# A change to a kernel

A Trainium2 kernel in raw Bass. Each change is traced through the code before it is run; then its result is given, and at the end why.

## The inputs

From the reference program:

~~~python
kernel_name = 'mk_sandwich_d1_jaxref_r4_6669b2'
~~~

The reference program's inputs, by name, type and shape:

~~~text
L0_attn_x: float32 [8, 512, 256]
L0_attn_w_q: float32 [256, 1024]
L0_attn_w_kv: float32 [256, 2048]
L0_attn_w_out: float32 [1024, 256]
L0_attn_b_out: float32 [256]
L0_attn_scale: float32 [1, 16, 1, 1]
L0_ffn_w1_w: float32 [1024, 256]
L0_ffn_w1_s: float32 [1024]
L0_ffn_w2_w: float32 [1024, 256]
L0_ffn_w2_s: float32 [1024]
L0_ffn_h1_w: float32 [1024, 1024]
L0_ffn_h1_s: float32 [1024]
L0_ffn_h2_w: float32 [1024, 1024]
L0_ffn_h2_s: float32 [1024]
L0_ffn_w3_w: float32 [256, 1024]
L0_ffn_w3_s: float32 [256]
~~~

## The kernel

This version passes the check below. Parts that the changes do not touch are left out, as marked.

~~~python
import concourse.bass as bass
from concourse import mybir
from contextlib import ExitStack
import numpy as np
B, S, D, H, DH = 8, 512, 256, 16, 64
HP = H // 2
NT = S // 128
HID = 1024
KH = HID // 128
EPS = 1e-5
TINY = 1e-24
TOP = 80.0
NG = B * H
NP = B * HP
NQ = B * 4
NU = 2 * NG
SLOTS = NU + 13
HEAD = NU - 7
f32, f32r, i32 = mybir.dt.float32, mybir.dt.float32r, mybir.dt.int32
ALU, ACT, AX = mybir.AluOpType, mybir.ActivationFunctionType, mybir.AxisListType
class Queue:
    def __init__(self, engine, sems):
        self.e, self.sems, self.seen = engine, sems, {}
    def wait_ge(self, name, value):
        if value > self.seen.get(name, 0):
            self.e.wait_ge(self.sems[name], value)
            self.seen[name] = value
class Semaphores(dict):
    def __init__(self, nc, ctx):
        super().__init__()
        self.nc, self.ctx = nc, ctx
    def __missing__(self, name):
        self[name] = self.ctx.enter_context(self.nc.semaphore("s_" + name))
        return self[name]
WPOS = {0: 1, 1: 2, 2: 3, 3: 4, 7: 5, 4: 6, 5: 7, 6: 8}
WQ = {0: 2, 1: 4, 2: 7, 3: 8}
WO_ALL = 12
def slot(i):
    g, c = divmod(i, 2)
    b, h = divmod(g, H)
    live = i < NU
    nb, nq = (b, h // 4 + 1) if h < 12 else (b + 1, 0)
    return g, c, b, h, i % 8, live, nb, nq, live and nb < B
def quad_of(i):
    n = (i - 15) // 8
    return n if i % 8 == 7 and 0 <= n < NQ else None
def bank_plan():
    order = [("x", 0), ("x", 1)] + [("qk", t) for t in range(NT)]
    order += [("v", 0), ("Tk", 0), ("Tq", 0), ("v", 1)]
    for i in range(SLOTS):
        g, c, b, h, r, live, nb, nq, more = slot(i)
        if more and r < 4:
            order.append(("qk", (nb * 4 + nq) * NT + r))
        if live and r in (0, 1):
            order.append(("Tk" if r == 0 else "Tq", i // 4 + 1))
        if more and r in (4, 5):
            order.append(("v", 2 * (nb * 4 + nq) + r - 4))
        if more and r == 6:
            order += [("Tk", i // 4 + 1), ("Tq", i // 4 + 1)]
        if quad_of(i) is not None:
            order += [("y", 2 * quad_of(i)), ("y", 2 * quad_of(i) + 1)]
        if b + 1 < B and i % 32 in (22, 23):
            order.append(("x", 2 * (b + 1) + i % 32 - 22))
        if i == HEAD + 9:
            order += [("x3", 0), ("x3", 1)]
    for b in range(1, B):
        order += [("x3", 2 * b), ("x3", 2 * b + 1)]
    plan, last, n = {}, {}, 0
    for user in order:
        bank = user[1] % 2 if user[0] == "x3" else n % 3
        n += user[0] != "x3"
        plan[user] = bank, last.get(bank)
        last[bank] = user
    return plan
PLAN = bank_plan()
def wait_bank(q, user):
    bank, before = PLAN[user]
    if before is not None:
        kind, n = before
        if kind == "x":
            q.wait_ge("xh", n + 1)
            q.wait_ge("xl", n + 1)
        elif kind == "qk":
            q.wait_ge("qkn", n + 1)
        elif kind == "v":
            q.wait_ge("vh", 2 * (n + 1))
            q.wait_ge("vl", 2 * (n + 1))
        elif kind == "Tq":
            q.wait_ge("thq", n + 1)
            q.wait_ge("tlq", n + 1)
        elif kind == "Tk":
            q.wait_ge("thk", n + 1)
            q.wait_ge("tlk", n + 1)
        elif kind == "y":
            q.wait_ge("yb", n + 1)
        elif kind == "x3":
            q.wait_ge("xh3", n + 1)
            q.wait_ge("xl3", n + 1)
    return bank
def free1(q):
    q.wait_ge("v", 4 * 4 * B)
    q.wait_ge("Tq", NP)
    q.wait_ge("Tk", NP)
    q.wait_ge("ssum", NQ * NT)
    q.wait_ge("xn", NT * B)
def free2(q):
    q.wait_ge("pv", NU)
    q.wait_ge("ph", NU)
    q.wait_ge("pl", NU)
def free3(q):
    q.wait_ge("out", 2 * NQ)
    q.wait_ge("on", 2 * NP)
    q.wait_ge("nl", NP)
def free4(q):
    q.wait_ge("x1", 16 * B)
    q.wait_ge("x1r", NT * B)
def free_for_piece(q, n):
    (free1 if n < 12 else free2 if n < 18 else free3 if n < 20 else free4)(q)
FIRST = {0: 0, 1: 4, 2: 12, 3: 20}
COUNT = {0: 4, 1: 8, 2: 8, 3: 2}
PIECES = 22
def layer_of(n):
    return 0 if n < 4 else 1 if n < 12 else 2 if n < 20 else 3
# ... lines 124 to 137 left out
STEP = piece_steps()
MS = ((0, 1), (2,), (3,), (4,), (5,), (6,), (7,))
def grp(b, n, m):
    return 32 * b + (2 * m + 2 if n == 0 else 8 + 8 * n + m + 1)
def hcount(b, n, m):
    return 24 * b + 8 * n + m + 1
def wait_low(q, layer):
    last = FIRST[layer] + COUNT[layer] - 1
    for n in range(max(0, last - 2), last + 1):
        q.wait_ge(f"plo{n % 3}", 16 * (n // 3 + 1))
def wait_last(q, b, n):
    if n == 0:
        q.wait_ge("w3", NT * b)
    else:
        q.wait_ge("grp", grp(b, n - 1, KH - 1))
def sync_program(q, M):
    e, S = q.e, q.sems
    stage = M.stage
    def load_x(b):
        if b:
            q.wait_ge("xT", 2 * b)
        e.dma_start(M.xt[:, :, :], M.x[b]).then_inc(S["x"], 16)
    def load_wo(k):
        if k >= 2:
            q.wait_ge("wh", 9 + k - 2)
            q.wait_ge("wl", 9 + k - 2)
        e.dma_start(M.ostage[k % 2], M.wout[:, 2 * k:2 * k + 2, :]).then_inc(S[f"wldo{k}"], 16)
    def stack(n, j, odd):
        g = 2 * n + odd
        own, other = slice(64 * odd, 64 * odd + 64), slice(64 - 64 * odd, 128 - 64 * odd)
        to = (M.KS if j else M.QS)[:, g % 3, :].bitcast(f32)
        high, low = (M.th[own, j, :].bitcast(f32), (M.tlk if j else M.tlq)[own, :].bitcast(f32))
        q.wait_ge("thk" if j else "thq", n + 1)
        if g >= 3:
            q.wait_ge("s", 2 * (g - 2))
        e.dma_start(to[own, :], high).then_inc(S[f"k{n % 2}{j}{odd}0"], 16)
        if j == 0:
            e.dma_start(to[other, :], high).then_inc(S[f"k{n % 2}{j}{odd}1"], 16)
        q.wait_ge("tlk" if j else "tlq", n + 1)
        if j:
            e.dma_start(to[other, :], low).then_inc(S[f"k{n % 2}{j}{odd}1"], 16)
        else:
            e.dma_start(M.TZ[own, odd, n % 2, :].bitcast(f32), low).then_inc(S[f"k{n % 2}{j}{odd}2"], 16)
    def take_sums(g):
        n, odd = divmod(g, 2)
        row, to = slice(64 - odd, 65 - odd), slice(64 * odd, 64 * odd + 64)
        q.wait_ge("ev", g + 1)
        q.wait_ge("rp", n - 1)
        e.dma_start(M.Dp[to, n % 2, :], M.Ev[row, g % 4, :].rearrange("p (a b) -> p a b", b=8)
                    ).then_inc(S[f"dp{n % 2}{odd}"], 16)
    def store_rec(n):
        q.wait_ge("rp", n + 1)
        e.dma_start(M.rows[n], M.Rp[:, n % 2, :]).then_inc(S[f"rw{n % 2}"], 16)
    def spread_rec(n):
        q.wait_ge(f"rw{n % 2}", 16 * (n // 2 + 1))
        q.wait_ge("on", 2 * (n - 1))
        for odd in range(2):
            row = M.rows[n, 64 * odd:64 * odd + 64, :].rearrange("a b -> (a b)")
            e.dma_start(M.Rb[64 * odd:64 * odd + 64, n % 2, :], row.unsqueeze(0).to_broadcast([64, 512])
                        ).then_inc(S[f"rb{n % 2}{odd}"], 16)
    def load_xr(b):
        q.wait_ge("x1", 16 * b)
        q.wait_ge("wh", WO_ALL)
        q.wait_ge("wl", WO_ALL)
        e.dma_start(M.xr[:, :, :], M.x[b]).then_inc(S["xr"], 16)
    def store_x1(b):
        q.wait_ge("x1r", NT * b + NT)
        e.dma_start(M.x1[b], M.xr[:, :, :]).then_inc(S["x1"], 16)
# ... lines 206 to 223 left out
    def load_xv(b):
        if b >= 2:
            q.wait_ge(f"store{b % 2}", 16 * (b // 2))
        q.wait_ge("x1", 16 * (b + 1))
        free1(q)
        e.dma_start(M.xv[:, b % 2, :, :], M.x1[b]).then_inc(S[f"x1{b % 2}"], 16)
# ... lines 230 to 258 left out
        e.dma_start(stage[n], M.wqkv[:, n % 2, n // 2, :]).then_inc(S[f"wld{n}"], 16)
    for k in range(2):
        load_wo(k)
    for j in (1, 0):
        for odd in (0, 1):
            stack(0, j, odd)
    for i in range(SLOTS):
        g, c, b, h, r, live, nb, nq, more = slot(i)
        i32_, pb, n = i % 32, i // 32 - 1, i // 4 + 1
        if i in (5, 6):
            load_wo(i - 3)
        if i % 2 == 0 and 0 <= i // 2 - 2 < NG:
            take_sums(i // 2 - 2)
        if i % 4 == 0 and 0 <= i // 4 - 2 < NP:
            spread_rec(i // 4 - 2)
        if live and r == 0:
            stack(n, 1, 0)
        if live and r == 1:
            stack(n, 1, 1)
            stack(n, 0, 0)
        if live and r == 2:
            stack(n, 0, 1)
        if more and r == 6:
            for odd in (0, 1):
                stack(n, 1, odd)
            for odd in (0, 1):
                stack(n, 0, odd)
        if i % 4 == 3 and 0 <= i // 4 - 1 < NP:
            store_rec(i // 4 - 1)
        if i - NU == 10:
# ... lines 289 to 319 left out
def pool_program(q, M):
    e, S = q.e, q.sems
    e.memset(M.ident[:, :], 0.0).then_inc(S["c0"])
    e.memset(M.half[:, :], -0.5).then_inc(S["c0"])
    e.memset(M.TZ[:, :, :, :].bitcast(f32), 0.0).then_inc(S["tz"])
    for part, value in enumerate((1.0, 0.0)):
        e.memset(M.V[:, :, part, 64:65].bitcast(f32), value).then_inc(S["vc"])
    q.wait_ge("c0", 2)
    e.affine_select(out=M.ident[:, :], in_=M.ident[:, :], compare_op=ALU.not_equal, fill=1.0, base=0,
                    pattern=[[-1, 128]], channel_multiplier=1).then_inc(S["c1"])
    def norm_root(b):
        q.wait_ge("ve", b + 1)
        e.tensor_tensor(M.rd[:, :], M.ve[:, :], M.half[:, 0:NT], ALU.pow).then_inc(S["rd"])
    def head_root(u):
        ss, rs, qd = M.ss[:, u % 2, :], M.rs[:, u % 2, :], (u // NT) % 4
        q.wait_ge("ssum", u + 1)
        e.tensor_scalar_max(ss, ss, TINY).then_inc(S["smax"])
        q.wait_ge("smax", u + 1)
        q.wait_ge("qkn", u - 1)
        e.tensor_tensor(rs, ss, M.half[:, :], ALU.pow).then_inc(S["rs"])
        q.wait_ge("rs", u + 1)
        q.wait_ge("eq", 3)
        e.tensor_tensor(rs, rs, M.eq[:, qd, :, :, :].rearrange("p b c d -> p (b c d)"), ALU.mult).then_inc(S["rq"])
    def o_high(n):
        q.wait_ge("on", 2 * n + 2)
        q.wait_ge("out", 2 * (n // 2) - 2)
        e.tensor_copy(M.nh[:, n % 2, :], M.on[:, n % 2, :]).then_inc(S["nh"])
    def out_root(b):
        q.wait_ge("ve2", b + 1)
        e.tensor_tensor(M.rd2[:, :], M.ve2[:, :], M.half[:, 0:NT], ALU.pow).then_inc(S["rd2"])
    def split_piece(n):
        if n >= PIECES:
            return
        v, f = M.piece_views(n)
        q.wait_ge("fh", n + 1)
        e.tensor_tensor(v, v, f.bitcast(f32), ALU.subtract).then_inc(S["fl"])
    def flag(n):
        layer = layer_of(n)
        if 0 <= n < PIECES and n + 1 == FIRST[layer] + COUNT[layer]:
            q.wait_ge("tot", layer + 1)
            e.partition_all_reduce(M.flag[:, layer:layer + 1], M.tot[:, layer:layer + 1], 128,
                                   bass.bass_isa.ReduceOp.add).then_inc(S["flag"])
    def norm_root3(b):
        q.wait_ge("ve3", b + 1)
        e.tensor_tensor(M.rd[:, :], M.ve[:, :], M.half[:, 0:NT], ALU.pow).then_inc(S["rd3"])
    def out_root4(b):
        q.wait_ge("ve4", b + 1)
        e.tensor_tensor(M.rd2[:, :], M.ve2[:, :], M.half[:, 0:NT], ALU.pow).then_inc(S["rd4"])
    def store(b):
        q.wait_ge("x2", NT * b + NT)
        e.dma_start(M.out[b], M.xv[:, b % 2, :, :]).then_inc(S[f"store{b % 2}"], 16)
    norm_root(0)
    for t in range(NT):
        head_root(t)
    for i in range(SLOTS):
        g, c, b, h, r, live, nb, nq, more = slot(i)
        i32_, pb = i % 32, i // 32 - 1
        if more and r < 4:
            head_root((nb * 4 + nq) * NT + r)
        if i % 4 == 1 and 0 <= i // 4 - 2 < NP:
            o_high(i // 4 - 2)
        if i - NU == 8:
            out_root(B - 1)
        if 0 <= pb < B - 1 and i32_ == 9:
            out_root(pb)
        if b + 1 < B and i32_ == 16:
            norm_root(b + 1)
        if ("slot", i) in STEP:
            flag(STEP["slot", i] - 1)
# ... lines 389 to 408 left out
def act_program(q, M):
    e, S = q.e, q.sems
# ... lines 411 to 414 left out
    def x_high(b, k):
        bank = PLAN["x", 2 * b + k][0]
        q.wait_ge("xT", 2 * b + k + 1)
        q.wait_ge("v", 16 * b)
        e.activation(M.xh[:, k, :], M.G[bank][:, :], ACT.Copy).then_inc(S["xh"])
    def split_w(n):
        qd, k = divmod(n, 2)
        q.wait_ge(f"wld{n}", 16)
        e.activation(M.wh[:, k, qd, :], M.stage[n], ACT.Copy).then_inc(S["wh"])
    def split_wo(k):
        q.wait_ge(f"wldo{k}", 16)
        e.activation(M.oh[:, 2 * k:2 * k + 2, :], M.ostage[k % 2], ACT.Copy).then_inc(S["wh"])
    def square(u):
        bank = PLAN["qk", u][0]
        q.wait_ge("qk", u + 1)
        q.wait_ge("ssum", u)
        e.activation(M.sq[:, :], M.G[bank][:, :], ACT.Square).then_inc(S["sq"])
    def v_high(n):
        bank = PLAN["v", n][0]
        q.wait_ge("v", 2 * n + 2)
        q.wait_ge("pv", 8 * (n // 2 - 1))
        for src, hi, lo in M.v_move(bank, n):
            e.activation(hi, src, ACT.Copy).then_inc(S["vh"])
    def turn_high(n, j):
        bank = PLAN["Tk" if j else "Tq", n][0]
        q.wait_ge("Tk" if j else "Tq", n + 1)
        wait_stacked(q, n - 1, j)
        e.activation(M.th[:, j, :], M.G[bank][:, :], ACT.Copy).then_inc(S["thk" if j else "thq"])
    def exp(i):
        q.wait_ge("s", i + 1)
        q.wait_ge("sh", 2)
        q.wait_ge("pl", i - 1)
        q.wait_ge("wl", WPOS[1])
        h = (i // 2) % H
        e.activation(M.P[:, i % 2, :], M.SB[i % 2][:, :], ACT.Exp, bias=M.sh[:, h:h + 1]).then_inc(S["exp"])
    def p_high(u):
        q.wait_ge("exp", u + 1)
        q.wait_ge("pv", u - 2)
        e.activation(M.Ph[:, u % 3, :], M.P[:, u % 2, :], ACT.Copy).then_inc(S["ph"])
    def evacuate(g):
        q.wait_ge("pv", 2 * g + 2)
        q.wait_ge("on", 2 * (g // 2 - 1))
        q.wait_ge("wl", WPOS[6])
        e.activation(M.Ev[:, g % 4, :], M.OB[:, :], ACT.Copy).then_inc(S["ev"])
    def split_piece(n):
        if n >= PIECES:
# ... lines 461 to 465 left out
    def x3_high(b):
        for k in range(2):
            bank = PLAN["x3", 2 * b + k][0]
            q.wait_ge("xT3", 2 * b + k + 1)
            if b:
                q.wait_ge("grp", grp(b - 1, 0, KH - 1))
            free2(q)
            e.activation(M.xh3[:, k, :], M.TB[bank][:, :], ACT.Copy).then_inc(S["xh3"])
    def gate(b, n, m):
        u = m % 2
        q.wait_ge("grp", grp(b, n, m))
        q.wait_ge("cst", 64)
        if n == 0:
            q.wait_ge("ed", 8 * b + m - 1)
            free2(q)
            e.activation(M.gg[:, u, :], M.FB[(2 * m) % 4][:, :], ACT.Silu,
                         scale=M.sc["s1"][:, m:m + 1]).then_inc(S["ea"])
        else:
            q.wait_ge("hl", hcount(b, n, m) - 2)
            e.activation(M.hr[:, u, :], M.FB[m % 4][:, :], ACT.Gelu,
                         scale=M.sc["t1" if n == 1 else "t2"][:, m:m + 1]).then_inc(S["ea"])
    def high0(b, m):
        q.wait_ge("ed", 8 * b + m + 1)
        q.wait_ge("w3", NT * b)
        (free3 if b % 2 else free2)(q)
        e.activation(M.hh[b % 2][:, m, :], M.hr[:, m % 2, :], ACT.Copy).then_inc(S["hh0"])
    x_high(0, 0)
    x_high(0, 1)
# ... lines 494 to 500 left out
    turn_high(0, 0)
    split_w(3)
    v_high(1)
    split_w(7)
    for i in range(SLOTS):
        g, c, b, h, r, live, nb, nq, more = slot(i)
        i32_, n = i % 32, i // 4 + 1
        if live:
            exp(i)
            p_high(i)
# ... lines 511 to 513 left out
            split_w(4 + i)
        if i in (5, 6, 12, 13):
            split_wo(i - 5 if i < 7 else i - 10)
        if more and r < 4:
            square((nb * 4 + nq) * NT + r)
        if live and r in (0, 1):
            turn_high(n, 1 - r)
        if more and r in (4, 5):
            v_high(2 * (nb * 4 + nq) + r - 4)
        if more and r == 6:
            turn_high(n, 1)
            turn_high(n, 0)
        if b + 1 < B and i32_ in (22, 23):
            x_high(b + 1, i32_ - 22)
        if HEAD + 11 <= i < HEAD + 18:
            for m in MS[i - HEAD - 11]:
                gate(0, 0, m)
# ... lines 531 to 550 left out
            x3_high(b + 1)
            q.wait_ge("pre", b)
            e.activation(M.pre[:, :], M.sc["s1"][:, 0:1], ACT.Silu).then_inc(S["pre"])
def wait_stacked(q, n, j):
    if n >= 0:
        for odd in range(2):
            for part in range(2 if j else 3):
                q.wait_ge(f"k{n % 2}{j}{odd}{part}", 16 * (n // 2 + 1))
def vector_program(q, M):
    e, S = q.e, q.sems
    e.memset(M.eq[:, :, :, :, :].rearrange("p a b c d -> p (a b c d)"), 1.0).then_inc(S["eq"])
# ... lines 562 to 569 left out
    def stats(src, t, st, mv, name, n):
        e.bn_stats(st[:, t, :], src).then_inc(S[name + "a"])
        q.wait_ge(name + "a", n)
        e.bn_aggr(mv[:, t, :], st[:, t, :]).then_inc(S[name + "b"])
    def ln1(b, t):
        q.wait_ge("x", 16 * (b + 1))
        q.wait_ge("xn", NT * b)
        stats(M.xt[:, t, :], t, M.st, M.mv, "ln1", NT * b + t + 1)
        if t == NT - 1:
            q.wait_ge("ln1b", NT * b + NT)
            e.tensor_scalar_add(M.ve[:, :], M.mv[:, :, 1], EPS).then_inc(S["ve"])
    def ln1b(b, t):
        q.wait_ge("rd", b + 1)
        e.tensor_scalar(M.xt[:, t, :], M.xt[:, t, :], M.mv[:, t, 0:1], M.rd[:, t:t + 1],
                        ALU.subtract, ALU.mult).then_inc(S["xn"])
    def x_low(b, k):
        bank = PLAN["x", 2 * b + k][0]
        q.wait_ge("xh", 2 * b + k + 1)
        q.wait_ge("v", 16 * b)
        e.tensor_tensor(M.xl[:, k, :], M.G[bank][:, :], M.xh[:, k, :].bitcast(f32), ALU.subtract).then_inc(S["xl"])
    def split_w(n):
        qd, k = divmod(n, 2)
        q.wait_ge("wh", WPOS[n])
        e.tensor_tensor(M.wl[:, k, qd, :], M.stage[n], M.wh[:, k, qd, :].bitcast(f32),
                        ALU.subtract).then_inc(S["wl"])
    def split_wo(k):
        o = slice(2 * k, 2 * k + 2)
        q.wait_ge("wh", 9 + k)
        e.tensor_tensor(M.ol[:, o, :], M.ostage[k % 2], M.oh[:, o, :].bitcast(f32), ALU.subtract).then_inc(S["wl"])
    def head_sums(u):
        q.wait_ge("sq", u + 1)
        q.wait_ge("rs", u - 1)
        e.reduce_sum(M.ss[:, u % 2, :], M.sq[:, :].rearrange("p (h d) -> p h d", d=DH), AX.X).then_inc(S["ssum"])
    def head_scale(u):
        Q, t = divmod(u, NT)
        bank = PLAN["qk", u][0]
        r = M.rs[:, u % 2, :].unsqueeze(2).to_broadcast([128, 8, DH])
        q.wait_ge("rq", u + 1)
        q.wait_ge("Tq", 2 * Q - 2)
        q.wait_ge("Tk", 2 * Q - 2)
        e.tensor_tensor(M.qk[:, Q % 2, t, :].rearrange("p (h d) -> p h d", d=DH),
                        M.G[bank][:, :].rearrange("p (h d) -> p h d", d=DH), r, ALU.mult).then_inc(S["qkn"])
    def v_low(n):
        bank = PLAN["v", n][0]
        q.wait_ge("vh", 2 * n + 2)
        q.wait_ge("pv", 8 * (n // 2 - 1))
        for src, hi, lo in M.v_move(bank, n):
            e.tensor_tensor(lo, src, hi.bitcast(f32), ALU.subtract).then_inc(S["vl"])
    def turn_low(n, j):
        bank = PLAN["Tk" if j else "Tq", n][0]
        q.wait_ge("thk" if j else "thq", n + 1)
        wait_stacked(q, n - 1, j)
        e.tensor_tensor((M.tlk if j else M.tlq)[:, :], M.G[bank][:, :], M.th[:, j, :].bitcast(f32), ALU.subtract
                        ).then_inc(S["tlk" if j else "tlq"])
    def p_low(u):
        q.wait_ge("ph", u + 1)
        q.wait_ge("pv", u - 2)
        e.tensor_tensor(M.Pl[:, u % 3, :], M.P[:, u % 2, :], M.Ph[:, u % 3, :].bitcast(f32),
                        ALU.subtract).then_inc(S["pl"])
    def invert(n):
        for odd in range(2):
            q.wait_ge(f"dp{n % 2}{odd}", 16 * (n // 2 + 1))
        if n >= 2:
            q.wait_ge(f"rw{n % 2}", 16 * (n // 2))
        e.reciprocal(M.Rp[:, n % 2, :], M.Dp[:, n % 2, :]).then_inc(S["rp"])
    def normal(n):
        q.wait_ge("nl", n - 1)
        for odd in range(2):
            own = slice(64 * odd, 64 * odd + 64)
            q.wait_ge(f"rb{n % 2}{odd}", 16 * (n // 2 + 1))
            q.wait_ge("ev", 2 * n + odd + 1)
            e.tensor_tensor(M.on[own, n % 2, :], M.Ev[own, (2 * n + odd) % 4, :], M.Rb[own, n % 2, :],
                            ALU.mult).then_inc(S["on"])
    def o_low(n):
        q.wait_ge("nh", n + 1)
        q.wait_ge("out", 2 * (n // 2) - 2)
        e.tensor_tensor(M.nl[:, n % 2, :], M.on[:, n % 2, :], M.nh[:, n % 2, :].bitcast(f32),
                        ALU.subtract).then_inc(S["nl"])
    def add_part(Q, half):
        n = 2 * Q + half
        y = M.y[:, 2 * half:2 * half + 2, :]
# ... lines 651 to 664 left out
    def finish2(b, t):
        q.wait_ge("rd2", b + 1)
        e.tensor_scalar(M.y[:, t, :], M.y[:, t, :], M.mv2[:, t, 0:1], M.rd2[:, t:t + 1],
                        ALU.subtract, ALU.mult).then_inc(S["yn"])
        q.wait_ge("yn", NT * b + t + 1)
        q.wait_ge("xr", 16 * (b + 1))
        e.tensor_tensor(M.xr[:, t, :], M.xr[:, t, :], M.y[:, t, :], ALU.add).then_inc(S["x1r"])
# ... lines 672 to 702 left out
    def gate(b, m):
        u = m % 2
        q.wait_ge("grp", grp(b, 0, m))
        q.wait_ge("ea", hcount(b, 0, m))
        q.wait_ge("hl", hcount(b, 0, m) - 2)
        e.scalar_tensor_tensor(out=M.hr[:, u, :], in0=M.FB[(2 * m + 1) % 4][:, :], scalar=M.sc["s2"][:, m:m + 1],
                               in1=M.gg[:, u, :], op0=ALU.mult, op1=ALU.mult).then_inc(S["ed"])
# ... lines 710 to 757 left out
    turn_low(0, 0)
    split_w(3)
    v_low(1)
    split_w(7)
    scales = {}
    for i in range(SLOTS):
        g, c, b, h, r, live, nb, nq, more = slot(i)
        i32_, pb, tail, n = i % 32, i // 32 - 1, i - NU, i // 4 + 1
        if 0 <= i - 1 < NU:
            p_low(i - 1)
# ... lines 768 to 772 left out
            o_low(n - 3)
        if i % 4 == 3 and 0 <= n - 2 < NP:
            invert(n - 2)
        if i in scales:
            head_scale(scales.pop(i))
        if more and r < 4:
            scales[i + 1] = (nb * 4 + nq) * NT + r
            head_sums(scales[i + 1])
        if live and r in (0, 1):
            turn_low(n, 1 - r)
        if more and r in (4, 5):
            v_low(2 * (nb * 4 + nq) + r - 4)
        if more and r == 6:
            turn_low(n, 1)
            turn_low(n, 0)
        if i % 4 == 1 and 0 <= n - 3 < NP:
            normal(n - 3)
        if quad_of(i) is not None:
# ... lines 791 to 802 left out
            if i32_ in (11, 12, 13, 14):
                finish2(pb, i32_ - 11)
        if b + 1 < B:
            if i32_ in (13, 14, 15, 16):
                ln1(b + 1, i32_ - 13)
            if i32_ in (18, 19, 20, 21):
                ln1b(b + 1, i32_ - 18)
            if i32_ in (22, 23):
                x_low(b + 1, i32_ - 22)
        if HEAD + 11 <= i < HEAD + 18:
            for m in MS[i - HEAD - 11]:
                gate(0, m)
# ... lines 815 to 858 left out
def tensor_program(q, M):
    e, S = q.e, q.sems
    def x_turn(b, k):
        bank = wait_bank(q, ("x", 2 * b + k))
        q.wait_ge("xn", NT * b + NT)
        q.wait_ge("c1", 1)
        for t in range(NT):
            d = e.transpose(M.G[bank][:, t * 128:(t + 1) * 128], M.xt[:, t, k * 128:(k + 1) * 128], M.ident[:, :])
        d.then_inc(S["xT"])
    def project(t, qd, c0, c1, ps):
        xs = slice(t * 128, (t + 1) * 128)
        for k in range(2):
            todo = ((M.xh, M.wh), (M.xl, M.wh), (M.xh, M.wl))
            for n, (l, r) in enumerate(todo):
                d = e.matmul(ps, l[:, k, xs], r[:, k, qd, c0:c1], start=k == 0 and n == 0, stop=k == 1 and n == 2,
                             skip_group_check=True)
        return d
    def qk_tile(b, qd, t):
        u = (b * 4 + qd) * NT + t
        bank = wait_bank(q, ("qk", u))
        q.wait_ge("xh", 2 * b + 2)
        q.wait_ge("xl", 2 * b + 2)
        q.wait_ge("wh", WQ[qd])
        q.wait_ge("wl", WQ[qd])
        project(t, qd, 0, 512, M.G[bank][:, :]).then_inc(S["qk"])
    def v_tiles(b, qd, half):
        n = 2 * (b * 4 + qd) + half
        bank = wait_bank(q, ("v", n))
        q.wait_ge("xh", 2 * b + 2)
        q.wait_ge("xl", 2 * b + 2)
        for t in (2 * half, 2 * half + 1):
            o = (t % 2) * 256
            project(t, qd, 512, 768, M.G[bank][:, o:o + 256]).then_inc(S["v"])
    def turn(n, j):
        bank = wait_bank(q, ("Tk" if j else "Tq", n))
        q.wait_ge("qkn", NT * (n // 2 + 1))
        o = (n % 2) * 256 + j * 128
        for t in range(NT):
            d = e.transpose(M.G[bank][:, t * 128:(t + 1) * 128], M.qk[:, (n // 2) % 2, t, o:o + 128],
                            M.ident[:, :])
        d.then_inc(S["Tk" if j else "Tq"])
    def scores(i):
        g, c = divmod(i, 2)
        n, odd = g // 2, g % 2
        for j in range(2):
            for part in range(2 if j else 3):
                q.wait_ge(f"k{n % 2}{j}{odd}{part}", 16 * (n // 2 + 1))
        q.wait_ge("tz", 1)
        q.wait_ge("exp", i - 1)
        for j in range(2):
            ps, js = M.SB[i % 2][:, j * 512:j * 512 + 512], slice((2 * c + j) * 128, (2 * c + j + 1) * 128)
            e.matmul(ps, M.KS[:, g % 3, js], M.QS[:, g % 3, :], start=True, stop=False)
            d = e.matmul(ps, M.KS[:, g % 3, js], M.TZ[:, odd, n % 2, :], start=False, stop=True)
        d.then_inc(S["s"])
    def values(u):
        g, c = divmod(u, 2)
        Q = g // 4
        q.wait_ge("ph", u + 1)
        q.wait_ge("pl", u + 1)
        q.wait_ge("vc", 2)
        q.wait_ge("vh", 4 * Q + 4)
        q.wait_ge("vl", 4 * Q + 4)
        q.wait_ge("ev", g)
        for j in range(2):
            jt = 2 * c + j
            both, low = M.v_operands(Q, jt, g % 4)
            for m, (v, p) in enumerate(((both, M.Ph), (both, M.Pl), (low, M.Ph))):
                d = e.matmul(M.OB[:, :], v, p[:, u % 3, j * 512:(j + 1) * 512], start=jt == 0 and m == 0,
                             stop=jt == 3 and m == 2)
        d.then_inc(S["pv"])
    def outp(Q, half):
        bank = wait_bank(q, ("y", 2 * Q + half))
        q.wait_ge("nl", 2 * Q + 2)
        q.wait_ge("wh", WO_ALL)
        q.wait_ge("wl", WO_ALL)
        for t in (2 * half, 2 * half + 1):
            ts = slice(t * 128, (t + 1) * 128)
            ps = M.G[bank][:, (t % 2) * 256:(t % 2) * 256 + 256]
            for p in range(2):
                for m, (l, r) in enumerate(((M.nh, M.oh), (M.nl, M.oh), (M.nh, M.ol))):
                    d = e.matmul(ps, l[:, p, ts], r[:, 2 * (Q % 4) + p, :], start=p == 0 and m == 0,
                                 stop=p == 1 and m == 2, skip_group_check=True)
        d.then_inc(S["out"])
    def turn3(b):
        for k in range(2):
            bank = wait_bank(q, ("x3", 2 * b + k))
            q.wait_ge("xn3", NT * b + NT)
            for t in range(NT):
                d = e.transpose(M.TB[bank][:, t * 128:(t + 1) * 128], M.xn[:, t, k * 128:(k + 1) * 128],
                                M.ident[:, :])
            d.then_inc(S["xT3"])
# ... lines 950 to 987 left out
        ps = M.FB[m % 4][:, :]
# ... lines 989 to 1039 left out
    x_turn(0, 0)
    x_turn(0, 1)
    for t in range(NT):
        qk_tile(0, 0, t)
    v_tiles(0, 0, 0)
    turn(0, 1)
    turn(0, 0)
    v_tiles(0, 0, 1)
    for i in range(SLOTS):
        g, c, b, h, r, live, nb, nq, more = slot(i)
        i32_, n = i % 32, i // 4 + 1
        if live:
            scores(i)
        if 0 <= i - 2 < NU:
            values(i - 2)
        if more and r < 4:
            qk_tile(nb, nq, r)
        if live and r in (0, 1):
            turn(n, 1 - r)
        if more and r in (4, 5):
            v_tiles(nb, nq, r - 4)
        if more and r == 6:
            turn(n, 1)
            turn(n, 0)
        if quad_of(i) is not None:
            outp(quad_of(i), 0)
            outp(quad_of(i), 1)
        if b + 1 < B and i32_ in (22, 23):
            x_turn(b + 1, i32_ - 22)
        if i == HEAD + 9:
            turn3(0)
        if HEAD + 11 <= i < HEAD + 18:
# ... lines 1072 to 1086 left out
    def v_operands(self, Q, jt, k):
        at, odd = 8 * (Q % 2) + 2 * jt + k // 2, k % 2
        return self.V[:, at, 0, odd:odd + 128], self.V[:, at, 1, odd:odd + 128]
    def piece_views(self, n):
        flat = self.stg[:, n % 3, :]
        return (flat.rearrange("p (a b) -> p a b", a=4) if layer_of(n) == 3 else flat), self.pieces[n][1]
def attention_memory(M, sb):
    M.wh = sb("wh", [128, 2, 4, 768], f32r)
    M.wl = sb("wl", [128, 2, 4, 768], f32r)
    M.xt = sb("xt", [128, NT, 256], f32)
    M.xh = sb("xh", [128, 2, 512], f32r)
    M.xl = sb("xl", [128, 2, 512], f32r)
    M.qk = sb("qk", [128, 2, NT, 512], f32)
    M.sq = sb("sq", [128, 512], f32)
    M.V = sb("V", [128, 2 * NT * 2, 2, 129], f32r)
    M.th = sb("th", [128, 2, 512], f32r)
    M.tlq = sb("tlq", [128, 512], f32r)
    M.tlk = sb("tlk", [128, 512], f32r)
    M.KS = sb("KS", [128, 3, 512], f32r)
    M.QS = sb("QS", [128, 3, 512], f32r)
    M.TZ = sb("TZ", [128, 2, 2, 512], f32r)
    M.P = sb("P", [128, 2, 1024], f32)
    M.Ph = sb("Ph", [128, 3, 1024], f32r)
    M.Pl = sb("Pl", [128, 3, 1024], f32r)
    work = sb("work", [128, 8, 512], f32)
    M.Ev, M.Rb, M.on = work[:, 0:4, :], work[:, 4:6, :], work[:, 6:8, :]
    M.nh = sb("nh", [128, 2, 512], f32r)
    M.nl = sb("nl", [128, 2, 512], f32r)
    M.oh = sb("oh", [128, HP, 256], f32r)
    M.ol = sb("ol", [128, HP, 256], f32r)
    M.y = sb("y", [128, NT, 256], f32)
    M.xr = sb("xr", [128, NT, 256], f32)
    M.bb = sb("bb", [128, 256], f32)
    M.es = sb("es", [128, H], f32)
    M.sh = sb("sh", [128, H], f32)
    M.eq = sb("eq", [128, 4, 2, 2, 2], f32)
    M.ss = sb("ss", [128, 2, 8], f32)
    M.rs = sb("rs", [128, 2, 8], f32)
    M.Dp = sb("Dp", [128, 2, 8], f32)
    M.Rp = sb("Rp", [128, 2, 8], f32)
    flat = work[:, :, :].rearrange("p a b -> p (a b)")
    M.stage = ([M.P[:, i, 0:768] for i in range(2)] + [flat[:, i * 768:(i + 1) * 768] for i in range(5)]
               + [M.y[:, :, :].rearrange("p a b -> p (a b)")[:, 0:768]])
    M.ostage = [M.xr[:, 0:2, :], M.xr[:, 2:4, :]]
def feed_forward_memory(M, sb):
    M.f1 = sb("f1", [128, 2, HID], f32r)
    M.f2 = sb("f2", [128, 2, HID], f32r)
    M.f3 = sb("f3", [128, KH, HID], f32r)
    M.stg = sb("stg", [128, 3, 1024], f32)
    M.xv = sb("xv", [128, 2, NT, D], f32)
    M.xn = sb("xn", [128, NT, D], f32)
    M.junk = sb("junk", [128, 1024], mybir.dt.uint8)
    M.xh3 = sb("xh2", [128, 2, 512], f32r)
    M.xl3 = sb("xl2", [128, 2, 512], f32r)
    M.gg = sb("gg", [128, 2, 512], f32)
    M.hr = sb("hr", [128, 2, 512], f32)
    hh0 = sb("hh0", [128, KH, 512], f32r)
    hl0 = sb("hl0", [128, KH, 512], f32r)
    M.R = sb("R", [128, 2, 1024], f32r)
    M.f4 = sb("f4", [128, KH, HID], f32r)
    hh1 = sb("hh1", [128, KH, 512], f32r)
    hl1 = sb("hl1", [128, KH, 512], f32r)
    M.f5 = sb("f5", [128, KH, D], f32r)
    M.yf = sb("yf", [128, NT, D], f32)
    M.s3b = sb("s3b", [128, D], f32)
    M.hh, M.hl = (hh0, hh1), (hl0, hl1)
def build(nc, x, wqkv, wout, bout, scale, w1, w2, h1, h2, w3, s1, s2, t1, t2, s3, out):
    M = Memory()
    M.x, M.wqkv, M.wout, M.bout, M.scale, M.s3, M.out = x, wqkv, wout, bout, scale, s3, out
    M.rows = nc.dram_tensor("rows", (NP, 128, 8), f32, kind="Internal").ap()
    M.x1 = nc.dram_tensor("x1", (B, 128, NT, 256), f32, kind="Internal").ap()
    M.low12, M.low3, M.low4, M.low5 = (
        nc.dram_tensor("low%d" % i, s, f32, kind="Internal").ap() for i, s in enumerate((
            (128, KH, 4, 128), (128, KH, KH, 128), (128, KH, KH, 128), (128, KH, D))))
    with ExitStack() as ctx:
        sems = Semaphores(nc, ctx)
        def on(stack):
            return lambda name, shape, dt: stack.enter_context(nc.sbuf_tensor(name, shape, dt))
        M.SB = [ctx.enter_context(nc.psum_tensor(f"pair{i}", [128, 1024], f32)) for i in range(2)]
        M.G = [ctx.enter_context(nc.psum_tensor(f"bank{i}", [128, 512], f32)) for i in range(3)]
        M.OB = ctx.enter_context(nc.psum_tensor("bank3", [128, 512], f32))
        M.FB = [M.SB[i][:, j * 512:j * 512 + 512] for i in range(2) for j in range(2)]
        M.TB, M.WB = M.G[0:2], [M.G[2], M.OB]
        sb = on(ctx)
        M.ident, M.half = sb("ident", [128, 128], f32), sb("half", [128, 8], f32)
        M.cnt, M.tot = sb("cnt", [128, 32], f32), sb("tot", [128, 4], f32)
        M.flag, M.pre = sb("flag", [128, 4], f32), sb("pre", [128, 1], f32)
        M.sc = {n: sb("c" + n, [128, KH], f32) for n in ("s1", "s2", "t1", "t2")}
        M.constants = [(n, M.sc[n][:, :], a) for n, a in (("s1", s1), ("s2", s2), ("t1", t1), ("t2", t2))]
        M.st, M.mv = sb("st3", [128, NT, 6], f32), sb("mv3", [128, NT, 2], f32)
        M.ve, M.rd = sb("ve3", [128, NT], f32), sb("rd3", [128, NT], f32)
        M.st2, M.mv2 = sb("st4", [128, NT, 6], f32), sb("mv4", [128, NT, 2], f32)
        M.ve2, M.rd2 = sb("ve4", [128, NT], f32), sb("rd4", [128, NT], f32)
# ... lines 1180 to 1183 left out
        M.pieces = []
# ... lines 1185 to 1187 left out
        for w, f, low in ((h1, M.f3, M.low3), (h2, M.f4, M.low4)):
# ... lines 1189 to 1195 left out
            def _(e):
                sync_program(Queue(e, sems), M)
            @block.gpsimd
            def _(e):
                pool_program(Queue(e, sems), M)
            @block.scalar
            def _(e):
                act_program(Queue(e, sems), M)
            @block.vector
            def _(e):
                vector_program(Queue(e, sems), M)
            @block.tensor
            def _(e):
                tensor_program(Queue(e, sems), M)
def kernel(**inputs):
    import concourse.bacc as bacc
    from concourse.bass_utils import run_bass_kernel_spmd as run
    def c(a):
        return np.ascontiguousarray(a)
# ... lines 1215 to 1218 left out
    qk = np.stack([wq, wk], axis=3).reshape(D, 4, 512)
    wqkv = np.concatenate([qk, wv], axis=2).reshape(2, 128, 4, 768).transpose(1, 0, 2, 3)
    def rows(w):
        return c(w.reshape(-1, 128, w.shape[1]).transpose(1, 0, 2))
    def cols(v):
        return c(v.reshape(-1, 128).T)
# ... lines 1225 to 1237 left out
    args = [nc.dram_tensor("in_" + k, a.shape, mybir.dt.from_np(a.dtype), kind="ExternalInput").ap()
            for k, a in arrays.items()]
    o = nc.dram_tensor("out_0", (B, 128, NT, D), mybir.dt.float32, kind="ExternalOutput").ap()
# ... lines 1241 to 1245 left out
~~~

## The check

Each version is built for the chip and then run in the instruction-level simulator with its race detector on. The run must end, and the outputs must be finite and agree with the reference within bounds. A version can fail by a data race, a semaphore race, a deadlock, NaN or inf, wrong values, a read of memory that it has not written, or a refusal by the build. The simulator fills memory that was never written with NaN and refuses most reads of bytes that still belong to an earlier tile.

## Change 1, to the kernel above

~~~diff
--- before.py
+++ after.py
@@ -37,30 +37,33 @@
 WO_ALL = 12
 def slot(i):
     g, c = divmod(i, 2)
-    b, h = divmod(g, H)
-    live = i < NU
-    nb, nq = (b, h // 4 + 1) if h < 12 else (b + 1, 0)
-    return g, c, b, h, i % 8, live, nb, nq, live and nb < B
+    return g, c, g // H, i % 8, i < NU
+def tiles_of(i):
+    todo = {6: [(i // 8 + 2, 0)], 0: [(i // 8 + 1, 1)], 1: [(i // 8 + 1, 2)], 2: [(i // 8 + 1, 3)]}.get(i % 8, [])
+    return [NT * Q + t for Q, t in todo if Q < NQ]
+def values_of(i):
+    Q = i // 8 + 1
+    return 2 * Q + i % 8 - 3 if i % 8 in (3, 4) and Q < NQ else None
+def pair_of(i):
+    n = 2 * (i // 8) + {0: 1, 5: 2}.get(i % 8, NP)
+    return n if n < NP else None
 def quad_of(i):
     n = (i - 15) // 8
     return n if i % 8 == 7 and 0 <= n < NQ else None
 def bank_plan():
     order = [("x", 0), ("x", 1)] + [("qk", t) for t in range(NT)]
-    order += [("v", 0), ("Tk", 0), ("Tq", 0), ("v", 1)]
+    order += [("v", 0), ("Tk", 0), ("Tq", 0), ("v", 1), ("qk", NT)]
     for i in range(SLOTS):
-        g, c, b, h, r, live, nb, nq, more = slot(i)
-        if more and r < 4:
-            order.append(("qk", (nb * 4 + nq) * NT + r))
-        if live and r in (0, 1):
-            order.append(("Tk" if r == 0 else "Tq", i // 4 + 1))
-        if more and r in (4, 5):
-            order.append(("v", 2 * (nb * 4 + nq) + r - 4))
-        if more and r == 6:
-            order += [("Tk", i // 4 + 1), ("Tq", i // 4 + 1)]
+        g, c, b, r, live = slot(i)
+        order += [("qk", u) for u in tiles_of(i)]
+        if values_of(i) is not None:
+            order.append(("v", values_of(i)))
+        if pair_of(i) is not None:
+            order += [("Tk", pair_of(i)), ("Tq", pair_of(i))]
         if quad_of(i) is not None:
             order += [("y", 2 * quad_of(i)), ("y", 2 * quad_of(i) + 1)]
-        if b + 1 < B and i % 32 in (22, 23):
-            order.append(("x", 2 * (b + 1) + i % 32 - 22))
+        if b + 1 < B and i % 32 in (20, 21):
+            order.append(("x", 2 * (b + 1) + i % 32 - 20))
         if i == HEAD + 9:
             order += [("x3", 0), ("x3", 1)]
     for b in range(1, B):
@@ -162,22 +165,15 @@
             q.wait_ge("wh", 9 + k - 2)
             q.wait_ge("wl", 9 + k - 2)
         e.dma_start(M.ostage[k % 2], M.wout[:, 2 * k:2 * k + 2, :]).then_inc(S[f"wldo{k}"], 16)
-    def stack(n, j, odd):
-        g = 2 * n + odd
-        own, other = slice(64 * odd, 64 * odd + 64), slice(64 - 64 * odd, 128 - 64 * odd)
-        to = (M.KS if j else M.QS)[:, g % 3, :].bitcast(f32)
-        high, low = (M.th[own, j, :].bitcast(f32), (M.tlk if j else M.tlq)[own, :].bitcast(f32))
-        q.wait_ge("thk" if j else "thq", n + 1)
+    def stack(n, odd):
+        g, own = 2 * n + odd, slice(64 * odd, 64 * odd + 64)
+        to = M.stack[:, g % 3, :, :].bitcast(f32)
+        for name in ("thk", "thq", "tlk", "tlq"):
+            q.wait_ge(name, n + 1)
         if g >= 3:
             q.wait_ge("s", 2 * (g - 2))
-        e.dma_start(to[own, :], high).then_inc(S[f"k{n % 2}{j}{odd}0"], 16)
-        if j == 0:
-            e.dma_start(to[other, :], high).then_inc(S[f"k{n % 2}{j}{odd}1"], 16)
-        q.wait_ge("tlk" if j else "tlq", n + 1)
-        if j:
-            e.dma_start(to[other, :], low).then_inc(S[f"k{n % 2}{j}{odd}1"], 16)
-        else:
-            e.dma_start(M.TZ[own, odd, n % 2, :].bitcast(f32), low).then_inc(S[f"k{n % 2}{j}{odd}2"], 16)
+        e.dma_start(to[0:64, :, :], M.turned[own, 1:4, :].bitcast(f32)).then_inc(S[f"k{n % 2}{odd}0"], 16)
+        e.dma_start(to[64:128, 0:2, :], M.turned[own, 0:3:2, :].bitcast(f32)).then_inc(S[f"k{n % 2}{odd}1"], 16)
     def take_sums(g):
         n, odd = divmod(g, 2)
         row, to = slice(64 - odd, 65 - odd), slice(64 * odd, 64 * odd + 64)
@@ -191,10 +187,8 @@
     def spread_rec(n):
         q.wait_ge(f"rw{n % 2}", 16 * (n // 2 + 1))
         q.wait_ge("on", 2 * (n - 1))
-        for odd in range(2):
-            row = M.rows[n, 64 * odd:64 * odd + 64, :].rearrange("a b -> (a b)")
-            e.dma_start(M.Rb[64 * odd:64 * odd + 64, n % 2, :], row.unsqueeze(0).to_broadcast([64, 512])
-                        ).then_inc(S[f"rb{n % 2}{odd}"], 16)
+        row = M.rows[n].rearrange("(o a) b -> o (a b)", o=2).unsqueeze(1).to_broadcast([2, 64, 512])
+        e.dma_start(M.Rb[:, n % 2, :], row).then_inc(S[f"rb{n % 2}"], 16)
     def load_xr(b):
         q.wait_ge("x1", 16 * b)
         q.wait_ge("wh", WO_ALL)
@@ -259,30 +253,21 @@
         e.dma_start(stage[n], M.wqkv[:, n % 2, n // 2, :]).then_inc(S[f"wld{n}"], 16)
     for k in range(2):
         load_wo(k)
-    for j in (1, 0):
-        for odd in (0, 1):
-            stack(0, j, odd)
+    for odd in (0, 1):
+        stack(0, odd)
     for i in range(SLOTS):
-        g, c, b, h, r, live, nb, nq, more = slot(i)
-        i32_, pb, n = i % 32, i // 32 - 1, i // 4 + 1
+        g, c, b, r, live = slot(i)
+        i32_, pb = i % 32, i // 32 - 1
         if i in (5, 6):
             load_wo(i - 3)
         if i % 2 == 0 and 0 <= i // 2 - 2 < NG:
             take_sums(i // 2 - 2)
         if i % 4 == 0 and 0 <= i // 4 - 2 < NP:
             spread_rec(i // 4 - 2)
-        if live and r == 0:
-            stack(n, 1, 0)
-        if live and r == 1:
-            stack(n, 1, 1)
-            stack(n, 0, 0)
-        if live and r == 2:
-            stack(n, 0, 1)
-        if more and r == 6:
-            for odd in (0, 1):
-                stack(n, 1, odd)
-            for odd in (0, 1):
-                stack(n, 0, odd)
+        if pair_of(i) is not None:
+            stack(pair_of(i), 0)
+        if i and pair_of(i - 1) is not None:
+            stack(pair_of(i - 1), 1)
         if i % 4 == 3 and 0 <= i // 4 - 1 < NP:
             store_rec(i // 4 - 1)
         if i - NU == 10:
@@ -321,12 +306,15 @@
     e, S = q.e, q.sems
     e.memset(M.ident[:, :], 0.0).then_inc(S["c0"])
     e.memset(M.half[:, :], -0.5).then_inc(S["c0"])
-    e.memset(M.TZ[:, :, :, :].bitcast(f32), 0.0).then_inc(S["tz"])
     for part, value in enumerate((1.0, 0.0)):
         e.memset(M.V[:, :, part, 64:65].bitcast(f32), value).then_inc(S["vc"])
     q.wait_ge("c0", 2)
     e.affine_select(out=M.ident[:, :], in_=M.ident[:, :], compare_op=ALU.not_equal, fill=1.0, base=0,
                     pattern=[[-1, 128]], channel_multiplier=1).then_inc(S["c1"])
+    q.wait_ge("vc", 2)
+    q.wait_ge("c1", 1)
+    e.memset(M.stack[64:128, :, 2, :].bitcast(f32), 0.0).then_inc(S["tz"])
+    q.wait_ge("tz", 1)
     def norm_root(b):
         q.wait_ge("ve", b + 1)
         e.tensor_tensor(M.rd[:, :], M.ve[:, :], M.half[:, 0:NT], ALU.pow).then_inc(S["rd"])
@@ -369,20 +357,20 @@
         q.wait_ge("x2", NT * b + NT)
         e.dma_start(M.out[b], M.xv[:, b % 2, :, :]).then_inc(S[f"store{b % 2}"], 16)
     norm_root(0)
-    for t in range(NT):
+    for t in range(NT + 1):
         head_root(t)
     for i in range(SLOTS):
-        g, c, b, h, r, live, nb, nq, more = slot(i)
+        g, c, b, r, live = slot(i)
         i32_, pb = i % 32, i // 32 - 1
-        if more and r < 4:
-            head_root((nb * 4 + nq) * NT + r)
+        for u in tiles_of(i):
+            head_root(u)
         if i % 4 == 1 and 0 <= i // 4 - 2 < NP:
             o_high(i // 4 - 2)
         if i - NU == 8:
             out_root(B - 1)
         if 0 <= pb < B - 1 and i32_ == 9:
             out_root(pb)
-        if b + 1 < B and i32_ == 16:
+        if b + 1 < B and i32_ == 13:
             norm_root(b + 1)
         if ("slot", i) in STEP:
             flag(STEP["slot", i] - 1)
@@ -438,8 +426,8 @@
     def turn_high(n, j):
         bank = PLAN["Tk" if j else "Tq", n][0]
         q.wait_ge("Tk" if j else "Tq", n + 1)
-        wait_stacked(q, n - 1, j)
-        e.activation(M.th[:, j, :], M.G[bank][:, :], ACT.Copy).then_inc(S["thk" if j else "thq"])
+        wait_stacked(q, n - 1)
+        e.activation(M.turned[:, 1 if j else 2, :], M.G[bank][:, :], ACT.Copy).then_inc(S["thk" if j else "thq"])
     def exp(i):
         q.wait_ge("s", i + 1)
         q.wait_ge("sh", 2)
@@ -501,10 +489,10 @@
     turn_high(0, 0)
     split_w(3)
     v_high(1)
+    square(NT)
     split_w(7)
     for i in range(SLOTS):
-        g, c, b, h, r, live, nb, nq, more = slot(i)
-        i32_, n = i % 32, i // 4 + 1
+        g, c, b, r, live = slot(i)
         if live:
             exp(i)
             p_high(i)
@@ -514,17 +502,15 @@
             split_w(4 + i)
         if i in (5, 6, 12, 13):
             split_wo(i - 5 if i < 7 else i - 10)
-        if more and r < 4:
-            square((nb * 4 + nq) * NT + r)
-        if live and r in (0, 1):
-            turn_high(n, 1 - r)
-        if more and r in (4, 5):
-            v_high(2 * (nb * 4 + nq) + r - 4)
-        if more and r == 6:
-            turn_high(n, 1)
-            turn_high(n, 0)
-        if b + 1 < B and i32_ in (22, 23):
-            x_high(b + 1, i32_ - 22)
+        for u in tiles_of(i):
+            square(u)
+        if values_of(i) is not None:
+            v_high(values_of(i))
+        if pair_of(i) is not None:
+            turn_high(pair_of(i), 1)
+            turn_high(pair_of(i), 0)
+        if b + 1 < B and i % 32 in (20, 21):
+            x_high(b + 1, i % 32 - 20)
         if HEAD + 11 <= i < HEAD + 18:
             for m in MS[i - HEAD - 11]:
                 gate(0, 0, m)
@@ -551,11 +537,11 @@
             x3_high(b + 1)
             q.wait_ge("pre", b)
             e.activation(M.pre[:, :], M.sc["s1"][:, 0:1], ACT.Silu).then_inc(S["pre"])
-def wait_stacked(q, n, j):
+def wait_stacked(q, n):
     if n >= 0:
         for odd in range(2):
-            for part in range(2 if j else 3):
-                q.wait_ge(f"k{n % 2}{j}{odd}{part}", 16 * (n // 2 + 1))
+            for part in range(2):
+                q.wait_ge(f"k{n % 2}{odd}{part}", 16 * (n // 2 + 1))
 def vector_program(q, M):
     e, S = q.e, q.sems
     e.memset(M.eq[:, :, :, :, :].rearrange("p a b c d -> p (a b c d)"), 1.0).then_inc(S["eq"])
@@ -618,8 +604,9 @@
     def turn_low(n, j):
         bank = PLAN["Tk" if j else "Tq", n][0]
         q.wait_ge("thk" if j else "thq", n + 1)
-        wait_stacked(q, n - 1, j)
-        e.tensor_tensor((M.tlk if j else M.tlq)[:, :], M.G[bank][:, :], M.th[:, j, :].bitcast(f32), ALU.subtract
+        wait_stacked(q, n - 1)
+        high, low = (1, 0) if j else (2, 3)
+        e.tensor_tensor(M.turned[:, low, :], M.G[bank][:, :], M.turned[:, high, :].bitcast(f32), ALU.subtract
                         ).then_inc(S["tlk" if j else "tlq"])
     def p_low(u):
         q.wait_ge("ph", u + 1)
@@ -636,7 +623,7 @@
         q.wait_ge("nl", n - 1)
         for odd in range(2):
             own = slice(64 * odd, 64 * odd + 64)
-            q.wait_ge(f"rb{n % 2}{odd}", 16 * (n // 2 + 1))
+            q.wait_ge(f"rb{n % 2}", 16 * (n // 2 + 1))
             q.wait_ge("ev", 2 * n + odd + 1)
             e.tensor_tensor(M.on[own, n % 2, :], M.Ev[own, (2 * n + odd) % 4, :], M.Rb[own, n % 2, :],
                             ALU.mult).then_inc(S["on"])
@@ -758,10 +745,11 @@
     turn_low(0, 0)
     split_w(3)
     v_low(1)
+    head_sums(NT)
     split_w(7)
-    scales = {}
+    head_scale(NT)
     for i in range(SLOTS):
-        g, c, b, h, r, live, nb, nq, more = slot(i)
+        g, c, b, r, live = slot(i)
         i32_, pb, tail, n = i % 32, i // 32 - 1, i - NU, i // 4 + 1
         if 0 <= i - 1 < NU:
             p_low(i - 1)
@@ -773,18 +761,15 @@
             o_low(n - 3)
         if i % 4 == 3 and 0 <= n - 2 < NP:
             invert(n - 2)
-        if i in scales:
-            head_scale(scales.pop(i))
-        if more and r < 4:
-            scales[i + 1] = (nb * 4 + nq) * NT + r
-            head_sums(scales[i + 1])
-        if live and r in (0, 1):
-            turn_low(n, 1 - r)
-        if more and r in (4, 5):
-            v_low(2 * (nb * 4 + nq) + r - 4)
-        if more and r == 6:
-            turn_low(n, 1)
-            turn_low(n, 0)
+        for u in tiles_of(i):
+            head_sums(u)
+        if values_of(i) is not None:
+            v_low(values_of(i))
+        if pair_of(i) is not None:
+            turn_low(pair_of(i), 1)
+            turn_low(pair_of(i), 0)
+        for u in tiles_of(i - 1) if i else []:
+            head_scale(u)
         if i % 4 == 1 and 0 <= n - 3 < NP:
             normal(n - 3)
         if quad_of(i) is not None:
@@ -803,12 +788,12 @@
             if i32_ in (11, 12, 13, 14):
                 finish2(pb, i32_ - 11)
         if b + 1 < B:
-            if i32_ in (13, 14, 15, 16):
-                ln1(b + 1, i32_ - 13)
-            if i32_ in (18, 19, 20, 21):
-                ln1b(b + 1, i32_ - 18)
-            if i32_ in (22, 23):
-                x_low(b + 1, i32_ - 22)
+            if i32_ in (10, 11, 12, 13):
+                ln1(b + 1, i32_ - 10)
+            if i32_ in (16, 17, 18, 19):
+                ln1b(b + 1, i32_ - 16)
+            if i32_ in (20, 21):
+                x_low(b + 1, i32_ - 20)
         if HEAD + 11 <= i < HEAD + 18:
             for m in MS[i - HEAD - 11]:
                 gate(0, m)
@@ -873,16 +858,16 @@
                 d = e.matmul(ps, l[:, k, xs], r[:, k, qd, c0:c1], start=k == 0 and n == 0, stop=k == 1 and n == 2,
                              skip_group_check=True)
         return d
-    def qk_tile(b, qd, t):
-        u = (b * 4 + qd) * NT + t
+    def qk_tile(u):
+        b, qd, t = u // (4 * NT), u // NT % 4, u % NT
         bank = wait_bank(q, ("qk", u))
         q.wait_ge("xh", 2 * b + 2)
         q.wait_ge("xl", 2 * b + 2)
         q.wait_ge("wh", WQ[qd])
         q.wait_ge("wl", WQ[qd])
         project(t, qd, 0, 512, M.G[bank][:, :]).then_inc(S["qk"])
-    def v_tiles(b, qd, half):
-        n = 2 * (b * 4 + qd) + half
+    def v_tiles(n):
+        b, qd, half = n // 8, n // 2 % 4, n % 2
         bank = wait_bank(q, ("v", n))
         q.wait_ge("xh", 2 * b + 2)
         q.wait_ge("xl", 2 * b + 2)
@@ -899,16 +884,16 @@
         d.then_inc(S["Tk" if j else "Tq"])
     def scores(i):
         g, c = divmod(i, 2)
-        n, odd = g // 2, g % 2
-        for j in range(2):
-            for part in range(2 if j else 3):
-                q.wait_ge(f"k{n % 2}{j}{odd}{part}", 16 * (n // 2 + 1))
+        n, k = g // 2, g % 3
+        for part in range(2):
+            q.wait_ge(f"k{n % 2}{g % 2}{part}", 16 * (n // 2 + 1))
         q.wait_ge("tz", 1)
         q.wait_ge("exp", i - 1)
         for j in range(2):
-            ps, js = M.SB[i % 2][:, j * 512:j * 512 + 512], slice((2 * c + j) * 128, (2 * c + j + 1) * 128)
-            e.matmul(ps, M.KS[:, g % 3, js], M.QS[:, g % 3, :], start=True, stop=False)
-            d = e.matmul(ps, M.KS[:, g % 3, js], M.TZ[:, odd, n % 2, :], start=False, stop=True)
+            ps = M.SB[i % 2][:, j * 512:j * 512 + 512]
+            key = M.stack[:, k, 0, (2 * c + j) * 128:(2 * c + j + 1) * 128]
+            e.matmul(ps, key, M.stack[:, k, 1, :], start=True, stop=False)
+            d = e.matmul(ps, key, M.stack[:, k, 2, :], start=False, stop=True)
         d.then_inc(S["s"])
     def values(u):
         g, c = divmod(u, 2)
@@ -1040,32 +1025,30 @@
     x_turn(0, 0)
     x_turn(0, 1)
     for t in range(NT):
-        qk_tile(0, 0, t)
-    v_tiles(0, 0, 0)
+        qk_tile(t)
+    v_tiles(0)
     turn(0, 1)
     turn(0, 0)
-    v_tiles(0, 0, 1)
+    v_tiles(1)
+    qk_tile(NT)
     for i in range(SLOTS):
-        g, c, b, h, r, live, nb, nq, more = slot(i)
-        i32_, n = i % 32, i // 4 + 1
+        g, c, b, r, live = slot(i)
         if live:
             scores(i)
         if 0 <= i - 2 < NU:
             values(i - 2)
-        if more and r < 4:
-            qk_tile(nb, nq, r)
-        if live and r in (0, 1):
-            turn(n, 1 - r)
-        if more and r in (4, 5):
-            v_tiles(nb, nq, r - 4)
-        if more and r == 6:
-            turn(n, 1)
-            turn(n, 0)
+        for u in tiles_of(i):
+            qk_tile(u)
+        if values_of(i) is not None:
+            v_tiles(values_of(i))
+        if pair_of(i) is not None:
+            turn(pair_of(i), 1)
+            turn(pair_of(i), 0)
         if quad_of(i) is not None:
             outp(quad_of(i), 0)
             outp(quad_of(i), 1)
-        if b + 1 < B and i32_ in (22, 23):
-            x_turn(b + 1, i32_ - 22)
+        if b + 1 < B and i % 32 in (20, 21):
+            x_turn(b + 1, i % 32 - 20)
         if i == HEAD + 9:
             turn3(0)
         if HEAD + 11 <= i < HEAD + 18:
@@ -1099,12 +1082,8 @@
     M.qk = sb("qk", [128, 2, NT, 512], f32)
     M.sq = sb("sq", [128, 512], f32)
     M.V = sb("V", [128, 2 * NT * 2, 2, 129], f32r)
-    M.th = sb("th", [128, 2, 512], f32r)
-    M.tlq = sb("tlq", [128, 512], f32r)
-    M.tlk = sb("tlk", [128, 512], f32r)
-    M.KS = sb("KS", [128, 3, 512], f32r)
-    M.QS = sb("QS", [128, 3, 512], f32r)
-    M.TZ = sb("TZ", [128, 2, 2, 512], f32r)
+    M.turned = sb("turned", [128, 4, 512], f32r)
+    M.stack = sb("stack", [128, 3, 3, 512], f32r)
     M.P = sb("P", [128, 2, 1024], f32)
     M.Ph = sb("Ph", [128, 3, 1024], f32r)
     M.Pl = sb("Pl", [128, 3, 1024], f32r)
~~~

### Trace

1. The diff, hunk by hunk.
 - `slot` shrinks to five values. `tiles_of`, `values_of` and `pair_of` now place qk tiles, V tiles and Tk/Tq turns. `bank_plan` uses them, adds `("qk", NT)` to the prologue, and moves x to slots 20, 21 of each 32.
 - Sync: `stack(n, odd)` issues two DMAs from `M.turned` into `M.stack`, with semaphores `k{n%2}{odd}{part}`. `spread_rec` becomes one DMA on `rb{n%2}`. The loop calls `stack` at `pair_of(i)` and `pair_of(i - 1)`.
 - Pool: the `TZ` memset becomes `M.stack[64:128, :, 2, :]`, `head_root` covers one more prologue tile, and `norm_root` moves to slot 13.
 - ACT: `turn_high` writes `turned` rows 1 and 2, `square(NT)` joins the prologue, and the loop uses the new helpers.
 - Vector: `turn_low` writes `turned` rows 0 and 3, and `normal` waits on `rb{n%2}`. The prologue gains `head_sums(NT)` and `head_scale(NT)`. The loop places `head_sums`, `v_low`, `turn_low`, then `head_scale` for `tiles_of(i - 1)`. ln1, ln1b and x_low move earlier.
 - Tensor: `qk_tile(u)`, `v_tiles(n)`, and `scores` reading `M.stack`; `qk_tile(NT)` joins the prologue.
 - Memory: `turned` and `stack` replace six buffers.

2. Do the helpers visit each tile once and in order? Slots 0, 1, 2 give u = 5, 6, 7; slot 6 gives 8; slots 8, 9, 10 give 9, 10, 11. With 4 in the prologue the sequence is unbroken. `values_of` gives 2, 3 at slots 3, 4. `pair_of` gives 1 at slot 0, 2 at slot 5, 3 at slot 8, 4 at slot 13, and last 63 at slot 248; slot 253 gives 64, which `n < NP` rejects. The counts agree.

3. Is the score stacking right? `turned` rows are 0 = K low, 1 = K high, 2 = Q high, 3 = Q low. `turned[own, 1:4]` puts Kh, Qh, Ql on partitions 0–63. `turned[own, 0:3:2]` puts Kl, Qh on 64–127 of columns 0 and 1. Column 2 on 64–127 is the zero memset, which no DMA overwrites, and `scores` waits `tz`. The products are KhQh + KlQh, then KhQl, the same three terms as before. Closed.

4. Are the buffers reused safely? `stack` for g ≥ 3 waits `s >= 2 * (g - 2)`, the last score of head g − 3, which used the same `g % 3`. `turn_high` and `turn_low` call `wait_stacked(q, n - 1)`, covering all four DMAs that read `turned`. For pair 2 at slot 5, `stack(1, 1)` needs s ≥ 2, met after slot 1. Each DMA has its own semaphore within a parity, and the next increment of that name is two pairs on. Closed by `wait_stacked`.

5. `spread_rec`: source [2, 64, 512] fills 128 partitions of `Rb`, half o from rows 64·o on. It waits `on >= 2 * (n - 1)`, so the reader of the same parity has finished. Its [128, 512] destination differs in rank from the source, as `take_sums` already pairs [64, 8] with [1, 64, 8]. Values are placed as before.

6. Moved x work: `x_turn` at 20 needs `xn` from ln1b at 16–19, and `xh`/`xl` are overwritten only after `v >= 16 * b`. For batch 1 that is the eight V tiles ending at slot 20, and `v_tiles` precedes `x_turn` there. Closed.

7. Memory: 4 rows of 512 for th/tlq/tlk and 10 for KS/QS/TZ become 4 plus 9. That is 2 KiB per partition less.

8. Bank chain, first trips. Numbering `order`: x0 = 0, x1 = 1, qk0–qk3 = 2–5, v0 = 6, Tk0 = 7, Tq0 = 8, v1 = 9, qk4 = 10. Slot 0 adds qk5 = 11, Tk1 = 12, Tq1 = 13. Slot 1 adds qk6 = 14. With `bank = n % 3`, qk5 and qk6 both take bank 2, and no user of bank 2 lies between them. So `wait_bank(q, ("qk", 6))` sees `before = ("qk", 5)` and issues `q.wait_ge("qkn", 6)`.

9. Who raises `qkn` to 6? Each `head_scale` increments it once; the prologue covers u = 0 to 4, giving 5. The sixth is `head_scale(5)`, issued by `for u in tiles_of(i - 1) if i else []:`. At i = 0 that list is empty; at i = 1 it holds 5. It therefore sits in the Vector queue at slot 1.

10. What precedes it there? At slot 1 `for u in tiles_of(i): head_sums(u)` comes first, with u = 6. It does `q.wait_ge("sq", 7)`. The seventh `sq` is `square(6)`, which does `q.wait_ge("qk", 7)`. The seventh `qk` is `qk_tile(6)`, which stands behind the `qkn >= 6` of step 8.
 The ring is closed: Tensor `qk_tile(6)` → Vector `head_scale(5)` → earlier in the same Vector queue, `head_sums(6)` → ACT `square(6)` → Tensor `qk_tile(6)`.

11. Could reordering or an earlier increment break the ring? The architecture page of the Trainium skill gives each engine its own instruction stream and program counter, synchronised only by semaphores, and its PSUM page calls Vector a strict FIFO queue. A blocked wait on `sq` therefore holds back `head_scale(5)`. No other printed line increments `qkn`, and no seeded value exceeds 5. The removed code ran `head_scale(scales.pop(i))` before `head_sums(scales[i + 1])`, so the previous bank was released before the next tile was awaited; the new order reverses those two.

12. Is slot 0 itself reachable? `qk_tile(5)` follows Tq0 in its bank, released by the prologue's `turn_high(0, 0)` and `turn_low(0, 0)`. Tk1 follows v1 and Tq1 follows qk4, released by prologue `head_scale(NT)`. Slot 0 passes, so slot 1 is the first block. The deciding lines of the loop are printed; parts of `act_program`, `pool_program` and others are left out, including the ACT and Vector loop middles, and those middles do not bear on this ring.

13. Weighing: stacking, reuse, x timing and memory close. The ring of steps 8–10 does not depend on timing and is met at slot 1 on every schedule. The forecast is that Tensor, ACT and Vector wait on each other for ever at u = 6, a deadlock.

Verdict before the run: it deadlocks (chance of passing: 3 in 100).

### Result

The version deadlocked.

~~~text
DeadlockException: Deadlock detected!
simulate(): machine quiescent with 18 timeline(s) still parked — deadlock:
  Core 0: PE waits for DVE, DVE waits for ACT, ACT waits for PE.
  The program has branches, so an instruction said to be still to come may never run.
  Core 0: PE is stuck at I-12195 (Matmult, kernel.py:858): s_qkn (Sem186) is 5 and must be >= 6. DVE I-7097 (TensorTensor, kernel.py:596) would add 1, but comes 2 instructions after I-7094, where DVE is stuck; 122 more instructions would add to it.
  Core 0: DVE is stuck at I-7094 (EventSemaphore, just before kernel.py:588): s_sq (Sem203) is 6 and must be >= 7. ACT I-3453 (Activation, kernel.py:419) would add 1, but comes 1 instruction after I-3452, where ACT is stuck; 121 more instruction
~~~

## Trying a fix

Steps 8 to 10 found this ring: PE's `s_qkn` 5 of 6 is `qk_tile(6)`, DVE's `s_sq` 6 of 7 is `head_sums(6)`, ahead of `head_scale(5)`. The repair tried here runs the previous slot's `head_scale` before the current slot's `head_sums`. The message's end is cut.

~~~diff
--- before.py
+++ after.py
@@ -762,4 +762,6 @@
         if i % 4 == 3 and 0 <= n - 2 < NP:
             invert(n - 2)
+        for u in tiles_of(i - 1) if i else []:
+            head_scale(u)
         for u in tiles_of(i):
             head_sums(u)
@@ -769,6 +771,4 @@
             turn_low(pair_of(i), 1)
             turn_low(pair_of(i), 0)
-        for u in tiles_of(i - 1) if i else []:
-            head_scale(u)
         if i % 4 == 1 and 0 <= n - 3 < NP:
             normal(n - 3)
~~~

No slot has more than three bank users, so each bank's previous user belongs to an earlier slot; a qk tile is now scaled before Vector awaits the next slot's bank users. `rq`, `Tq` and `Tk` for that scaling come from earlier slots. The edit adds no count or space. The risk is a hidden fault: the memory after `stack` moved by 2 KiB, and likely shares addresses with feed-forward buffers whose waits were left alone. A pass is likely. Chance of passing: 74 in 100.

The patched version passed the check.

The pass confirms that scaling first opens the ring, and no later fault shows in the simulator; the patched version was not run on a chip. The patch cures: Vector's order again releases a bank before it awaits the bank's next user. It gives up the change's later place for `head_scale`, so `head_sums`, at `i % 8` of 1 and 2, and `v_low`, at 3, now stand behind its `rq` wait; `turn_low` never shares a slot with it. The forecast's shared addresses rest on left-out lines.

## Why change 1 failed

The deciding rule is that the release of a bank must not stand in an in-order queue behind a wait that can be met only after the bank's next user has run. It follows from the printed waits and from the architecture page of the Trainium skill, by which each engine runs its own stream.

Before the change, the loop scaled the previous tile first, which kept this order.

A chip would hang as well, since no timing meets these waits.

The trace in hindsight. Steps 8 to 10 decided it, and their bank positions and counts hold. Step 4 is false at "For pair 2 at slot 5, `stack(1, 1)` needs s ≥ 2": that call belongs to pair 1 at slot 1, where g = 3. Pair 2 has g = 4 at slot 5 and g = 5 at slot 6, needing s of 4 and 6; both are met, as those scores are issued by slots 3 and 5. The conclusion on reuse stands.

The patched version keeps the stacking, the moved x work and the single `Rb` DMA, and no fault shows in them in the simulator. None of them was tested alone.

To carry over. When a change moves users of a rotating set of PSUM banks and delays the instruction that frees one, number the users again. For each adjacent pair on a bank, check that the first one's release does not stand in its queue behind a wait that needs the second, directly or through other engines.
